# Token-stage magnitude tables: exponentials for two groups moved into PSUM and issued earlier, and the third group's scaling moved to GpSimd

A Trainium2 kernel in raw Bass, reviewed for correctness before it was run.

## The reference

~~~python
import numpy as np
import jax
import jax.numpy as jnp
def _softmax(x, axis=-1):
    return jax.nn.softmax(x, axis=axis)
def _gelu(x):
    return jax.nn.gelu(x, approximate=True)
def _silu(x):
    return jax.nn.silu(x)
def _sigmoid(x):
    return jax.nn.sigmoid(x)
def _layernorm(x, axis=-1, eps=1e-05):
    m = jnp.mean(x, axis=axis, keepdims=True)
    v = jnp.var(x, axis=axis, keepdims=True)
    return (x - m) / jnp.sqrt(v + eps)
def _scatter_add(tgt, idx, src, axis=0):
    return tgt.at[idx].add(src)
def _segment_sum(src, seg, n):
    return jax.ops.segment_sum(src, seg, n)
kernel_name = 'mk_early_fusion_d1_tok_img2048_r4_1f2298'
def setup_inputs(seed: int=0):
    np.random.seed(seed)
    _w = jnp.asarray
    def _rec_inputs():
        import jax
        import jax.numpy as jnp
        _rk = jax.random.key(seed)
        x = -0.00178296 + 0.498989 * jax.random.normal(jax.random.fold_in(_rk, 1), (8, 256, 64, 2), jnp.float32)
        txt = 1.28965e-05 + 0.02 * jax.random.normal(jax.random.fold_in(_rk, 2), (8, 128, 512), jnp.float32)
        return (x, txt)
    x, txt = _rec_inputs()
    def _L0_tok_setup():
        import jax, jax.numpy as jnp
        import numpy as np
        H, N, CCH, LLEN = (256, 64, 1, 512)
        key = jax.random.key(seed)
        k1, k2 = jax.random.split(key, 2)
        log_dt = jax.random.uniform(k1, (H,), jnp.float32, float(np.log(0.001)), float(np.log(0.1)))
        C = 0.5 * jax.random.normal(k2, (CCH, H, N, 2), jnp.float32)
        log_w_real = jnp.full((H, N), float(np.log(0.5)), jnp.float32)
        w_imag = jnp.broadcast_to(np.pi * jnp.arange(N, dtype=jnp.float32), (H, N)) + jnp.zeros((H, N), jnp.float32)
        return {'C': C, 'log_dt': log_dt, 'log_w_real': log_w_real, 'w_imag': w_imag, 'L': LLEN}
    _L0_tok_all = _L0_tok_setup()
    _L0_tok_in = {k: v for k, v in _L0_tok_all.items() if k in ('log_dt', 'log_w_real', 'w_imag')}
    del _L0_tok_all
    def _L0_attn_setup():
        import jax, jax.numpy as jnp
        import numpy as np
        B, T, D_MODEL = (4, 1024, 512)
        D_LATENT = 128
        D_COMP = 64
        THETA = 10000.0
        LN_EPS = 1e-05
        def _rope_tables(seq_len: int, dim: int):
            inv_freq = 1.0 / THETA ** (jnp.arange(0, dim, 2, dtype=jnp.float32) / dim)
            freqs = jnp.arange(seq_len, dtype=jnp.float32)[:, None] * inv_freq[None, :]
            cos = jnp.concatenate([jnp.cos(freqs), jnp.cos(freqs)], axis=-1)
            sin = jnp.concatenate([jnp.sin(freqs), jnp.sin(freqs)], axis=-1)
            return (cos, sin)
        def _rotate_half(x):
            x1, x2 = jnp.split(x, 2, axis=-1)
            return jnp.concatenate([-x2, x1], axis=-1)
        key = jax.random.key(seed)
        ks = jax.random.split(key, 8)
        s = 0.02
        return {'x': jax.random.normal(ks[0], (B, T, D_MODEL), dtype=jnp.float32), 'W_to_kv': jax.random.normal(ks[1], (D_LATENT, D_MODEL), dtype=jnp.float32) * s, 'W_compress': jax.random.normal(ks[2], (D_COMP, D_LATENT), dtype=jnp.float32) * s, 'ln_gamma': jnp.ones((D_COMP,), dtype=jnp.float32), 'ln_beta': jnp.zeros((D_COMP,), dtype=jnp.float32), 'W_q_comp': jax.random.normal(ks[3], (D_COMP, D_COMP), dtype=jnp.float32) * s, 'W_kv_comp': jax.random.normal(ks[4], (2 * D_COMP, D_COMP), dtype=jnp.float32) * s, 'W_comp2lat': jax.random.normal(ks[5], (D_LATENT, D_COMP), dtype=jnp.float32) * s, 'W_out_res': jnp.zeros((D_MODEL, D_LATENT), dtype=jnp.float32), 'b_out_res': jnp.zeros((D_MODEL,), dtype=jnp.float32)}
    _L0_attn_all = _L0_attn_setup()
    _L0_attn_in = {k: v for k, v in _L0_attn_all.items() if k in ('W_to_kv', 'W_compress', 'ln_gamma', 'ln_beta', 'W_q_comp', 'W_kv_comp', 'W_comp2lat', 'W_out_res', 'b_out_res')}
    del _L0_attn_all
    def _L0_ffn_setup():
        import jax, jax.numpy as jnp
        import numpy as np
        N_EXPERTS = 8
        TOP_K = 2
        N_GROUP = 4
        TOPK_GROUP = 2
        ROUTED_SCALE = 1.0
        def _group_limited_topk(scores):
            T, N = scores.shape
            E = N // N_GROUP
            group_scores = scores.reshape(T, N_GROUP, E).max(axis=-1)
            _, gidx = jax.lax.top_k(group_scores, TOPK_GROUP)
            gmask = jax.nn.one_hot(gidx, N_GROUP, dtype=scores.dtype).sum(1)
            smask = jnp.repeat(gmask, E, axis=1)
            masked = jnp.where(smask > 0, scores, jnp.zeros((), scores.dtype))
            topk_w, topk_i = jax.lax.top_k(masked, TOP_K)
            return (topk_w, topk_i)
        key = jax.random.key(seed)
        ks = jax.random.split(key, 8)
        B, S, H, F, FS, N = (2, 256, 512, 352, 704, N_EXPERTS)
        std = jnp.float32(0.02)
        return {'hidden_states': jax.random.normal(ks[0], (B, S, H), jnp.float32), 'gate_weight': jax.random.normal(ks[1], (N, H), jnp.float32) * std, 'gate_w': jax.random.normal(ks[2], (N, F, H), jnp.float32) * std, 'up_w': jax.random.normal(ks[3], (N, F, H), jnp.float32) * std, 'down_w': jax.random.normal(ks[4], (N, H, F), jnp.float32) * std, 'sh_gate_w': jax.random.normal(ks[5], (FS, H), jnp.float32) * std, 'sh_up_w': jax.random.normal(ks[6], (FS, H), jnp.float32) * std, 'sh_down_w': jax.random.normal(ks[7], (H, FS), jnp.float32) * std}
    _L0_ffn_all = _L0_ffn_setup()
    _L0_ffn_in = {k: v for k, v in _L0_ffn_all.items() if k in ('gate_weight', 'gate_w', 'up_w', 'down_w', 'sh_gate_w', 'sh_up_w', 'sh_down_w')}
    del _L0_ffn_all
    return {'x': x, 'txt': txt, 'L0_tok_log_dt': _L0_tok_in['log_dt'], 'L0_tok_log_w_real': _L0_tok_in['log_w_real'], 'L0_tok_w_imag': _L0_tok_in['w_imag'], 'L0_attn_W_to_kv': _L0_attn_in['W_to_kv'], 'L0_attn_W_compress': _L0_attn_in['W_compress'], 'L0_attn_ln_gamma': _L0_attn_in['ln_gamma'], 'L0_attn_ln_beta': _L0_attn_in['ln_beta'], 'L0_attn_W_q_comp': _L0_attn_in['W_q_comp'], 'L0_attn_W_kv_comp': _L0_attn_in['W_kv_comp'], 'L0_attn_W_comp2lat': _L0_attn_in['W_comp2lat'], 'L0_attn_W_out_res': _L0_attn_in['W_out_res'], 'L0_attn_b_out_res': _L0_attn_in['b_out_res'], 'L0_ffn_gate_weight': _L0_ffn_in['gate_weight'], 'L0_ffn_gate_w': _L0_ffn_in['gate_w'], 'L0_ffn_up_w': _L0_ffn_in['up_w'], 'L0_ffn_down_w': _L0_ffn_in['down_w'], 'L0_ffn_sh_gate_w': _L0_ffn_in['sh_gate_w'], 'L0_ffn_sh_up_w': _L0_ffn_in['sh_up_w'], 'L0_ffn_sh_down_w': _L0_ffn_in['sh_down_w']}
def reference(x, txt, L0_tok_log_dt, L0_tok_log_w_real, L0_tok_w_imag, L0_attn_W_to_kv, L0_attn_W_compress, L0_attn_ln_gamma, L0_attn_ln_beta, L0_attn_W_q_comp, L0_attn_W_kv_comp, L0_attn_W_comp2lat, L0_attn_W_out_res, L0_attn_b_out_res, L0_ffn_gate_weight, L0_ffn_gate_w, L0_ffn_up_w, L0_ffn_down_w, L0_ffn_sh_gate_w, L0_ffn_sh_up_w, L0_ffn_sh_down_w):
    import jax
    import jax.numpy as jnp
    def _L0_tok_ref(C, log_dt, log_w_real, w_imag, L):
        import jax, jax.numpy as jnp
        import numpy as np
        H, N, CCH, LLEN = (256, 64, 1, 512)
        dt = jnp.exp(log_dt)
        Cc = C[..., 0] + 1j * C[..., 1]
        w = -jnp.exp(log_w_real) + 1j * w_imag
        dtA = w * dt[:, None]
        K = dtA[:, :, None] * jnp.arange(L)
        Cm = Cc * (jnp.exp(dtA) - 1.0) / w
        K = jnp.einsum('chn,hnl->chl', Cm, jnp.exp(K))
        return 2 * K.real
    def _L0_attn_ref(x, W_to_kv, W_compress, ln_gamma, ln_beta, W_q_comp, W_kv_comp, W_comp2lat, W_out_res, b_out_res):
        import jax, jax.numpy as jnp
        import numpy as np
        B, T, D_MODEL = (4, 1024, 512)
        D_LATENT = 128
        D_COMP = 64
        THETA = 10000.0
        LN_EPS = 1e-05
        def _rope_tables(seq_len: int, dim: int):
            inv_freq = 1.0 / THETA ** (jnp.arange(0, dim, 2, dtype=jnp.float32) / dim)
            freqs = jnp.arange(seq_len, dtype=jnp.float32)[:, None] * inv_freq[None, :]
            cos = jnp.concatenate([jnp.cos(freqs), jnp.cos(freqs)], axis=-1)
            sin = jnp.concatenate([jnp.sin(freqs), jnp.sin(freqs)], axis=-1)
            return (cos, sin)
        def _rotate_half(x):
            x1, x2 = jnp.split(x, 2, axis=-1)
            return jnp.concatenate([-x2, x1], axis=-1)
        Bx, Tx, _ = x.shape
        dc = W_compress.shape[0]
        kv_latent = x @ W_to_kv.T
        c = kv_latent @ W_compress.T
        mu = jnp.mean(c, axis=-1, keepdims=True)
        var = jnp.mean((c - mu) ** 2, axis=-1, keepdims=True)
        ch = (c - mu) * jax.lax.rsqrt(var + LN_EPS) * ln_gamma + ln_beta
        q = ch @ W_q_comp.T
        kv = ch @ W_kv_comp.T
        k, v = jnp.split(kv, 2, axis=-1)
        cos, sin = _rope_tables(Tx, dc)
        q = q * cos + _rotate_half(q) * sin
        k = k * cos + _rotate_half(k) * sin
        scale = 1.0 / jnp.sqrt(jnp.float32(dc))
        scores = jnp.einsum('btd,bsd->bts', q, k) * scale
        causal = jnp.tril(jnp.ones((Tx, Tx), dtype=bool))
        scores = jnp.where(causal[None], scores, jnp.float32(-1e+30))
        attn = jax.nn.softmax(scores, axis=-1)
        o = jnp.einsum('bts,bsd->btd', attn, v)
        z = o @ W_comp2lat.T
        out = z @ W_to_kv + z @ W_out_res.T + b_out_res
        return out
    def _L0_ffn_ref(hidden_states, gate_weight, gate_w, up_w, down_w, sh_gate_w, sh_up_w, sh_down_w):
        import jax, jax.numpy as jnp
        import numpy as np
        N_EXPERTS = 8
        TOP_K = 2
        N_GROUP = 4
        TOPK_GROUP = 2
        ROUTED_SCALE = 1.0
        def _group_limited_topk(scores):
            T, N = scores.shape
            E = N // N_GROUP
            group_scores = scores.reshape(T, N_GROUP, E).max(axis=-1)
            _, gidx = jax.lax.top_k(group_scores, TOPK_GROUP)
            gmask = jax.nn.one_hot(gidx, N_GROUP, dtype=scores.dtype).sum(1)
            smask = jnp.repeat(gmask, E, axis=1)
            masked = jnp.where(smask > 0, scores, jnp.zeros((), scores.dtype))
            topk_w, topk_i = jax.lax.top_k(masked, TOP_K)
            return (topk_w, topk_i)
        B, S, H = hidden_states.shape
        h = hidden_states.reshape(-1, H)
        logits = h.astype(jnp.float32) @ gate_weight.astype(jnp.float32).T
        scores = jax.nn.softmax(logits, axis=-1)
        topk_w, topk_i = _group_limited_topk(scores)
        topk_w = (topk_w * ROUTED_SCALE).astype(h.dtype)
        wmat = (jax.nn.one_hot(topk_i, N_EXPERTS, dtype=topk_w.dtype) * topk_w[..., None]).sum(axis=1)
        g = jnp.einsum('th,nfh->ntf', h, gate_w)
        u = jnp.einsum('th,nfh->ntf', h, up_w)
        e = jnp.einsum('ntf,nhf->nth', jax.nn.silu(g) * u, down_w)
        routed = jnp.einsum('nth,tn->th', e, wmat)
        sg = h @ sh_gate_w.T
        su = h @ sh_up_w.T
        shared = jax.nn.silu(sg) * su @ sh_down_w.T
        return (routed + shared).reshape(B, S, H)
    h = _L0_tok_ref(x, L0_tok_log_dt, L0_tok_log_w_real, L0_tok_w_imag, 512)
    h = jnp.concatenate([h, txt], axis=1)
    h = h + _L0_attn_ref(_layernorm(h, axis=-1), L0_attn_W_to_kv, L0_attn_W_compress, L0_attn_ln_gamma, L0_attn_ln_beta, L0_attn_W_q_comp, L0_attn_W_kv_comp, L0_attn_W_comp2lat, L0_attn_W_out_res, L0_attn_b_out_res)
    h = h + _L0_ffn_ref(_layernorm(h, axis=-1), L0_ffn_gate_weight, L0_ffn_gate_w, L0_ffn_up_w, L0_ffn_down_w, L0_ffn_sh_gate_w, L0_ffn_sh_up_w, L0_ffn_sh_down_w)
    return h
_drawn_inputs = setup_inputs
def setup_inputs(seed=0):
    import zlib
    import numpy as np
    out = dict(_drawn_inputs(seed))
    spreads = {'L0_tok_log_w_real': (-0.6931471824645996, 0.2),
     'L0_attn_ln_gamma': (1.0, 0.6),
     'L0_attn_ln_beta': (0.0, 0.1),
     'L0_attn_W_out_res': (0.0, 0.1),
     'L0_attn_b_out_res': (0.0, 0.1)}
    factors = {'L0_attn_W_q_comp': 8.0}
    for name, (base, spread) in spreads.items():
        noise = np.random.default_rng([zlib.crc32(name.encode()), seed]).standard_normal(out[name].shape)
        drawn = base * np.exp(spread * noise) if base else spread * noise
        out[name] = jnp.asarray(drawn.astype(out[name].dtype))
    for name, factor in factors.items():
        out[name] = (out[name] * factor).astype(out[name].dtype)
    return out
~~~

## The kernel before

This version passed the check below.

Parts that the change does not touch are left out, as marked.

~~~python
from contextlib import ExitStack
import concourse.bass as bass
import numpy as np
from concourse import mybir
F32 = mybir.dt.float32
I32 = mybir.dt.int32
U32 = mybir.dt.uint32
F16 = mybir.dt.float16
ALU = mybir.AluOpType
ACT = mybir.ActivationFunctionType
AX = mybir.AxisListType
P = 128
B, H, N, D = 8, 256, 64, 512
TXT = 128
S = H + TXT
TB = S // P
NT = B * TB
ROWS = B * S
DC = 64
E, EG = 8, 4
F = 352
KC = D // P
FCH = [(0, P), (P, P), (2 * P, F - 2 * P)]
BLK = 2 * KC * F + len(FCH) * D
NSH = 2
NB = NSH + E
SLOT_TILES = (2 * ROWS + E * (P - 1)) // P
HALF = N
PW, AW = 64, 8
HC = 32
NCHUNK = H // HC
LN_EPS = 1e-5
SCALE = DC**-0.5
MAGIC = 1.5 * 2.0**23
TWO_PI = 2 * np.pi
NEG = -1.0e30
WORK = 8640
X_SCALE = 2.0**11
W_SCALE = 2.0**8
TOP = 2.0**15
TINY = 2.0**-60
PIECES = 8
PIECE = BLK // PIECES
EARLY_BLOCKS = B // 2
class Steps:
# ... lines 46 to 48 left out
    def at(self, name, i=0):
# ... lines 50 to 52 left out
        return (i + 1) * len(self.names) + n
    def last(self, i=0):
        return self.done if not self.looped else (i + 1) * len(self.names) + self.done
    def turn(self):
# ... lines 57 to 67 left out
EARLY, NEARLY = columns([("phase", 1), ("half_pi", 1), ("half_pi_low", 1)])
ROPE, NROPE = columns([("cos", S), ("sin", S), ("mask", P)])
LATE, NLATE = columns([
    ("ident", P), ("before", P), ("ones", P), ("rank_g", EG), ("rank_e", E), ("one_e", E), ("slot_tile", SLOT_TILES), ("token", NT), ("scan", E * NT), ("minus_half", NT), ("w_scale", 1),
])
PAR, NPAR = columns([
# ... lines 74 to 76 left out
SIN_PI = 3.1415925
LIM = 0.5 - 2e-7
# ... lines 79 to 91 left out
def rope_table():
    dim = np.arange(0, DC, 2, dtype=np.float32) / np.float32(DC)
    inv = np.float32(1.0) / np.power(np.float32(10000.0), dim, dtype=np.float32)
    ang = (np.arange(S, dtype=np.float32)[:, None] * inv[None, :]).astype(np.float64)
    cos, sin = np.cos(ang).T, np.sin(ang).T
    p = np.arange(P)[:, None]
    return fill(ROPE, NROPE, {
        "cos": np.concatenate([cos] * 4), "sin": np.concatenate([-sin, sin, -sin, sin]),
        "mask": np.where(np.arange(P)[None, :] > p, NEG, 0.0),
    })
def late_table():
    p = np.arange(P)[:, None]
    return fill(LATE, NLATE, {
# ... lines 105 to 107 left out
        "scan": np.tile(np.arange(NT) > 0, E), "minus_half": -0.5, "w_scale": W_SCALE,
# ... lines 109 to 113 left out
def build(nc, a):
    with ExitStack() as ctx:
        def sb(name, shape, dt=F32):
            return ctx.enter_context(nc.sbuf_tensor(name, shape, dt))
        def sem(name):
            return ctx.enter_context(nc.semaphore(name))
        def steps(name, names, looped=False):
            return Steps(sem(name), names, looped)
        big = sb("big", [P, NB * BLK])
        work = sb("work", [P, WORK])
        early = sb("early", [P, NEARLY])
        late = sb("late", [P, NLATE])
        gate_T = sb("gate_T", [P, KC * E])
        PS = ctx.enter_context(nc.psum_tensor("PS", [P, 8, 512], F32))
        def cut(tile, at, *dims):
            n = int(np.prod(dims))
            v = tile[:, at:at + n]
# ... lines 131 to 133 left out
            return v.rearrange(f"p ({' '.join(names)}) -> p {' '.join(names)}", **dict(zip(names, dims)))
        def ec(name):
            return early[:, EARLY[name][0]:EARLY[name][1]]
        def lc(name):
            return late[:, LATE[name][0]:LATE[name][1]]
        ident = lc("ident")
        HT0 = NB * BLK - NT * D
        htok = cut(big, HT0, NT, D)
        Q = H * AW
        Y = cut(big, 0, B * AW, P)
        G3 = 3 * Q
        COS, U, V = cut(big, 4 * Q, G3), cut(big, 7 * Q, Q), cut(big, 8 * Q, Q)
        R2 = 9 * Q + NPAR + NROPE
        SIN = cut(big, R2, G3)
        ZR, WR, B1 = (COS[:, k * Q:(k + 1) * Q] for k in range(3))
        ZI, WI_, B2 = (SIN[:, k * Q:(k + 1) * Q] for k in range(3))
        P2, G1, G2 = ([cut(big, R2 + (3 + 2 * k + u) * Q, Q) for u in range(2)] for k in range(3))
        TURN, KT = cut(big, R2 + 3 * Q, G3), cut(big, R2 + 6 * Q, G3)
        MAG, CR, CI = cut(big, 0, G3), cut(big, 3 * Q, Q), cut(big, R2 + 9 * Q, Q)
        assert R2 + 10 * Q <= NB * BLK
        SA = [cut(work, k * H, H) for k in range(16)]
        P1 = [cut(work, 16 * H + u * Q, Q) for u in range(2)]
        assert Q == HC * PW
        s_early, s_dt, s_w, s_c, s_late, s_txt = (sem(n) for n in ("s_early", "s_dt", "s_w", "s_c", "s_late", "s_txt"))
        GROUPS = range(3)
        set_v = steps("set_v", [
            "xk", "xk2", "xf", "xf2", "xnum", "xden", "xrec", "xe", "xbits", "x", "rho", "rho8", "rho64", "s", "k", "k2", "s1", "s2", "s3", "r", "r2"]
            + [f"{x}{k}" for k in "zw" for x in ("n", "m", "f")]
            + ["a2", "b2", "m2", "im2", "den", "rden", "em", "sh2", "emsh", "t2", "er", "t3", "ei", "p1", "p2", "p3", "Dr", "p4", "p5", "p6", "Di",
               "al0", "al1", "be0", "be1"]
            + [f"{x}{g}" for g in GROUPS for x in ("kt", "gt")]
            + ["A1", "A2", "B1", "U", "B2", "V"] + [f"{x}{g}" for g in GROUPS for x in ("sin", "cos")])
        set_a = steps("set_a", ["xt", "th", "sh", "ch"] + [f"t{g}" for g in GROUPS]
                      + [f"{x}{g}" for g in GROUPS for x in ("sin", "abs", "cos")] + ["mag"])
        CHUNKS = range(NCHUNK)
        tok_v = steps("tok_v", [f"{x}_{n}" for n in CHUNKS for x in (("P1", "P2", "G1") if n % 2 == 0 else ("P1", "G1"))])
        tok_g = steps("tok_g", [f"{x}_{n}" for n in CHUNKS for x in (("G2",) if n % 2 == 0 else ("P2", "G2"))])
        tok_t = steps("tok_t", [f"{x}_{n}" for n in CHUNKS for x in (("zw", "wi") if n % 2 == 0 else ("zw",))])
        tok_e = steps("tok_e", [f"ev{n}{x}" for n in CHUNKS for x in "ab"])
        tok_p = steps("tok_p", [f"mm{n}{x}" for n in CHUNKS for x in "ab"])
        tr_p = steps("tr_p", [f"bank{k}" for k in range(2 * B)])
        tr_v = steps("tr_v", [f"bank{k}" for k in range(0, 2 * B, 2)])
        tr_a = steps("tr_a", [f"bank{k}" for k in range(1, 2 * B, 2)])
        XX, XK, XF, XTH = (cut(work, k * H, 2 * H) for k in (0, 4, 6, 8))
        BASE, RHOB = cut(work, 12 * H, 3 * H), cut(work, 16 * H, 3 * H)
        DT, EW, WI, S_, KS, TH, SH, CH, RZ, RW, RHO, R, X1, X2 = (
            SA[0], SA[1], SA[2], SA[3], SA[4], SA[5], SA[6], SA[7], BASE[:, 0:H], BASE[:, H:2 * H], RHOB[:, 2 * H:3 * H], BASE[:, 2 * H:3 * H], SA[8], SA[9])
        X3, X4, X5 = SA[10], SA[11], SA[15]
        AL, BE = SH, CH
        assert 19 * H <= 16 * H + 2 * Q
        def tok_sync(sp):
            sp.dma_start(cut(work, 0, 2 * H), a["dt_w"]).then_inc(s_dt, 16)
            sp.dma_start(WI, a["w_imag"]).then_inc(s_w, 16)
            sp.dma_start(early[:], a["early"]).then_inc(s_early, 16)
            sp.dma_start(CR, a["c_real"]).then_inc(s_c, 16)
            sp.dma_start(CI, a["c_imag"]).then_inc(s_c, 16)
            sp.dma_start(late[:], a["late"]).then_inc(s_late, 16)
            attn_sync(sp)
            sp.wait_ge(tok_p.sem, tok_p.at(f"mm{NCHUNK - 1}b"))
            sp.dma_start(htok[:, 2::3, :], a["txt"]).then_inc(s_txt, 16)
        def by_8(x):
            return x.rearrange("p (h a) -> p h a", a=AW)
        def tok_scalar(act):
            act.wait_ge(set_v.sem, set_v.at("xf2"))
            act.activation(XTH, XF, ACT.Tanh, scale=0.5).then_inc(set_a.now("xt"), 1)
            act.wait_ge(set_v.sem, set_v.at("rho"))
            act.activation(TH, RHO, ACT.Tanh, scale=0.5).then_inc(set_a.now("th"), 1)
            act.wait_ge(set_v.sem, set_v.at("r2"))
            act.wait_ge(s_early, 16)
            act.activation(SH, R, ACT.Sin, scale=SIN_PI).then_inc(set_a.now("sh"), 1)
            act.activation(CH, R, ACT.Sin, scale=SIN_PI, bias=ec("half_pi_low")).then_inc(set_a.now("ch"), 1)
            act.wait_ge(set_v.sem, set_v.at("fw"))
            for g in GROUPS:
                for j in range(AW):
                    out = by_8(TURN[:, g * Q:(g + 1) * Q])[:, :, j]
                    if g == 2:
                        last = act.activation(out, R, ACT.Identity, scale=float(j), bias=ec("phase"))
                    else:
                        last = act.activation(out, (RZ, RW)[g], ACT.Copy, scale=float(j))
                last.then_inc(set_a.now(f"t{g}"), 1)
            for g in GROUPS:
                part = slice(g * Q, (g + 1) * Q)
                act.wait_ge(set_v.sem, set_v.at(f"gt{g}"))
                act.activation(SIN[:, part], KT[:, part], ACT.Sin, scale=(2 if g == 2 else -2) * SIN_PI).then_inc(set_a.now(f"sin{g}"), 1)
                act.activation(TURN[:, part], KT[:, part], ACT.Abs).then_inc(set_a.now(f"abs{g}"), 1)
                act.wait_ge(set_a.sem, set_a.at(f"abs{g}"))
                act.activation(COS[:, part], TURN[:, part], ACT.Sin, scale=-2 * SIN_PI, bias=ec("half_pi")).then_inc(set_a.now(f"cos{g}"), 1)
            for j in range(AW):
                last = act.activation(by_8(MAG)[:, :, j], RHOB, ACT.Exp, scale=float(j))
            last.then_inc(set_a.now("mag"), 1)
            def tables(n):
                if n >= 2:
                    act.wait_ge(tok_v.sem, tok_v.at(f"G1_{n - 2}"))
                act.activation(PS[:, 4 + n % 2, :].rearrange("p (g x) -> p g x", g=2),
                               COS.rearrange("p (g x) -> p g x", g=3)[:, 0:2, n * HC * 8:(n + 1) * HC * 8], ACT.Copy).then_inc(
                    tok_t.now(f"zw_{n}"), 1)
                if n % 2 == 0:
                    act.activation(PS[:, 6, 0:HC * 8], WI_[:, n * HC * 8:(n + 1) * HC * 8], ACT.Copy).then_inc(tok_t.now(f"wi_{n}"), 1)
            act.wait_ge(set_v.sem, set_v.at("cos2"))
            tables(0)
            tables(1)
            for n in CHUNKS:
                if 1 <= n < NCHUNK - 1:
                    tables(n + 1)
                for x in range(2):
                    act.wait_ge(tok_p.sem, tok_p.at(f"mm{n}{'ab'[x]}"))
                    act.activation(Y[:, :, n * 16 + x * 8:n * 16 + x * 8 + 8],
                                   PS[:, 2 * (n % 2) + x, :].rearrange("p (h c) -> p c h", h=8), ACT.Copy).then_inc(
                        tok_e.now(f"ev{n}{'ab'[x]}"), 1)
            for k in range(1, 2 * B, 2):
                act.wait_ge(tr_p.sem, tr_p.at(f"bank{k}"))
                act.activation(tr_out(k), tr_in(k), ACT.Copy).then_inc(tr_a.now(f"bank{k}"), 1)
        def tr_out(k):
            c, a0 = k // 2, (k % 2) * 4
            return htok[:, 3 * c:3 * c + 2, a0 * PW:(a0 + 4) * PW].rearrange("p t (a b) -> p t a b", b=PW)
        def tr_in(k):
            return PS[:, 4 + k % 4, :].rearrange("p (a t b) -> p t a b", a=4, t=2)
        def hc(x):
            return x.rearrange("p (h c) -> p h c", c=B)
        def grid(x):
            return x.rearrange("p (h c a) -> p h c a", c=8, a=8)
        def slow(x, n):
            return by_8(x)[:, n * HC:(n + 1) * HC, :].unsqueeze(3).broadcast_to([P, HC, 8, 8])
        def fast(x, n):
            return by_8(x)[:, n * HC:(n + 1) * HC, :].unsqueeze(2).broadcast_to([P, HC, 8, 8])
        def tok_gpsimd(pool):
            pool.wait_ge(set_v.sem, set_v.at("cos2"))
            for n in CHUNKS:
                u = n % 2
                if n >= 2:
                    pool.wait_ge(tok_p.sem, tok_p.at(f"mm{n - 2}b"))
                if u == 1:
                    pool.tensor_tensor(grid(P2[u]), slow(WI_, n), fast(B2, n), ALU.mult).then_inc(tok_g.now(f"P2_{n}"), 1)
                pool.tensor_tensor(grid(G2[u]), slow(V, n), fast(ZI, n), ALU.mult).then_inc(tok_g.now(f"G2_{n}"), 1)
        def table(bank, at):
            return PS[:, bank, at:at + HC * 8].rearrange("p (h a) -> p h a", a=8)
        def tok_vector(dve):
            v = nc.vector
            def own():
                dve.wait_ge(set_v.sem, set_v.last())
            act_done = lambda name: dve.wait_ge(set_a.sem, set_a.at(name))
            dve.wait_ge(s_dt, 16)
            v.tensor_scalar(XK, XX, 1 / np.log(2), MAGIC, ALU.mult, ALU.add).then_inc(set_v.now("xk"), 1)
            own()
            v.tensor_scalar(XK, XK, MAGIC, -126.0, ALU.subtract, ALU.max).then_inc(set_v.now("xk2"), 1)
# ... lines 279 to 281 left out
            v.scalar_tensor_tensor(XF, XK, -(np.log(2) - LN2_HIGH), XF, ALU.mult, ALU.add).then_inc(set_v.now("xf2"), 1)
            act_done("xt")
            own()
            v.tensor_scalar(XX, XTH, 1.0, None, ALU.add).then_inc(set_v.now("xnum"), 1)
# ... lines 286 to 295 left out
            own()
            v.scalar_tensor_tensor(RHO, EW, -1.0, DT, ALU.mult, ALU.mult).then_inc(set_v.now("rho"), 1)
            own()
            v.tensor_scalar(RHOB[:, H:2 * H], RHO, 8.0, None, ALU.mult).then_inc(set_v.now("rho8"), 1)
            v.tensor_scalar(RHOB[:, 0:H], RHO, 64.0, None, ALU.mult).then_inc(set_v.now("rho64"), 1)
            dve.wait_ge(s_w, 16)
            v.tensor_tensor(S_, WI, DT, ALU.mult).then_inc(set_v.now("s"), 1)
# ... lines 303 to 325 left out
            v.reciprocal(X4, X4).then_inc(set_v.now("im2"), 1)
            act_done("th")
            v.tensor_scalar(X1, TH, -1.0, 1.0, ALU.mult, ALU.add).then_inc(set_v.now("den"), 1)
            own()
            v.reciprocal(X1, X1).then_inc(set_v.now("rden"), 1)
            own()
            v.scalar_tensor_tensor(TH, TH, 2.0, X1, ALU.mult, ALU.mult).then_inc(set_v.now("em"), 1)
            act_done("ch")
            own()
            v.scalar_tensor_tensor(X1, SH, 2.0, SH, ALU.mult, ALU.mult).then_inc(set_v.now("sh2"), 1)
# ... lines 336 to 364 left out
            v.tensor_scalar(BE[HALF:P], X1[HALF:P], -1.0, None, ALU.mult).then_inc(set_v.now("be1"), 1)
            for g in GROUPS:
                part = slice(g * Q, (g + 1) * Q)
                act_done(f"t{g}")
                v.tensor_scalar(KT[:, part], TURN[:, part], MAGIC, MAGIC, ALU.add, ALU.subtract).then_inc(set_v.now(f"kt{g}"), 1)
                own()
                v.tensor_tensor(KT[:, part], KT[:, part], TURN[:, part], ALU.subtract).then_inc(set_v.now(f"gt{g}"), 1)
            dve.wait_ge(s_c, 32)
            over = lambda x: x.unsqueeze(2).broadcast_to([P, H, B])
            v.tensor_tensor(hc(U), hc(CR), over(AL), ALU.mult).then_inc(set_v.now("A1"), 1)
            v.tensor_tensor(hc(V), hc(CR), over(BE), ALU.mult).then_inc(set_v.now("A2"), 1)
            own()
            v.tensor_tensor(hc(CR), hc(CI), over(BE), ALU.mult).then_inc(set_v.now("B1"), 1)
            own()
            v.tensor_tensor(U, U, CR, ALU.add).then_inc(set_v.now("U"), 1)
            v.tensor_tensor(hc(CI), hc(CI), over(AL), ALU.mult).then_inc(set_v.now("B2"), 1)
            own()
            v.tensor_tensor(V, V, CI, ALU.subtract).then_inc(set_v.now("V"), 1)
            act_done("mag")
            for g in GROUPS:
                part = slice(g * Q, (g + 1) * Q)
                v.tensor_tensor(SIN[:, part], SIN[:, part], MAG[:, part], ALU.mult).then_inc(set_v.now(f"sin{g}"), 1)
                v.tensor_tensor(COS[:, part], COS[:, part], MAG[:, part], ALU.mult).then_inc(set_v.now(f"cos{g}"), 1)
            own()
            for n in CHUNKS:
                u = n % 2
                if n >= 2:
                    dve.wait_ge(tok_p.sem, tok_p.at(f"mm{n - 2}b"))
                dve.wait_ge(tok_t.sem, tok_t.at(f"zw_{n}"))
                v.tensor_tensor(grid(P1[u]), table(4 + u, HC * 8).unsqueeze(3).broadcast_to([P, HC, 8, 8]), fast(B1, n), ALU.mult).then_inc(
                    tok_v.now(f"P1_{n}"), 1)
                if u == 0:
                    dve.wait_ge(tok_t.sem, tok_t.at(f"wi_{n}"))
                    v.tensor_tensor(grid(P2[u]), table(6, 0).unsqueeze(3).broadcast_to([P, HC, 8, 8]), fast(B2, n), ALU.mult).then_inc(
                        tok_v.now(f"P2_{n}"), 1)
                v.tensor_tensor(grid(G1[u]), slow(U, n), table(4 + u, 0).unsqueeze(2).broadcast_to([P, HC, 8, 8]), ALU.mult).then_inc(
                    tok_v.now(f"G1_{n}"), 1)
            dve.wait_ge(s_late, 16)
            for k in range(0, 2 * B, 2):
                dve.wait_ge(tr_p.sem, tr_p.at(f"bank{k}"))
                v.tensor_copy(tr_out(k), tr_in(k)).then_inc(tr_v.now(f"bank{k}"), 1)
        def tok_tensor(pe):
            for n in CHUNKS:
# ... lines 408 to 433 left out
        def alloc(*dims):
            at = at_next[0]
            at_next[0] += int(np.prod(dims))
            assert at_next[0] <= HT0
            return cut(big, at, *dims)
        par, rope = alloc(NPAR), alloc(NROPE)
        WCC, WSUM, WO = alloc(KC, DC), alloc(D), alloc(D)
        XN = [alloc(D) for _ in range(2)]
        XNT = [alloc(D) for _ in range(2)]
        CN, CH_T, QR, KROT, TQ, TK, VS, OT = alloc(3, 2 * DC), alloc(S), alloc(S), alloc(S), alloc(S), alloc(S), alloc(3, P), alloc(S)
        PR = [alloc(6 * P) for _ in range(2)]
        PT = [alloc(6 * P) for _ in range(2)]
        CSQ = TQ.rearrange("p (a b) -> p a b", a=3)
        st_at = [0]
        def small(*dims):
            at = st_at[0]
            st_at[0] += int(np.prod(dims))
            return cut(work, at, *dims)
        ST, MEAN, RS = small(NT, 6), small(NT), small(NT)
        CSUM, CVAR, CRS = small(6), small(6), small(6)
        NMAX, NMS, SUM, RSUM = small(2, 3), small(2, 3), small(2, 3), small(2, 3)
# ... lines 455 to 458 left out
        P_AT = [0, P, 3 * P]
        T_AT = [0, 3 * P, 5 * P]
        W6 = range(6)
        PAIRS = B // 2
        s_par, s_rope = sem("s_par"), sem("s_rope")
        STAT_STEPS = ["m_sum", "m_mean", "m_dev", "m_dev2", "m_ve", "m_vo", "m_eps"]
        pre_p = steps("pre_p", ["wcc", "wo"])
        pre_v = steps("pre_v", ["wsum", "wcc", "wo"] + [f"st{k}" for k in range(6)] + STAT_STEPS)
        pre_g = steps("pre_g", ["rs", "rs_rest"])
        rest_v = steps("rest_v", [f"st{k}" for k in range(6, NT)] + STAT_STEPS)
        co_v = steps("co_v", [f"x{w}" for w in W6] + ["csum", "cn", "csq", "cvar", "ceps", "chn"], True)
        co_p = steps("co_p", ["T0", "T1"] + [x for w in range(4) for x in (f"C{w}", f"T{w + 2}")] + ["C4", "C5"], True)
        co_a = steps("co_a", [f"xT{w}" for w in W6], True)
        co_g = steps("co_g", [f"hb{w}" for w in W6] + ["crs"], True)
        OUT_STEPS = ["h0", "h1", "st0", "h2", "st1", "h3", "h4", "st2", "h5", "st3", "st4", "st5"]
        at_v = steps("at_v", ["q1", "q2", "q", "k1", "k2", "k"]
                     + [f"{x}{b}" for b in range(2) for x in ("mx0_", "mx1_", "mx2_", "nms")]
                     + [f"{x}{b}" for b in range(2) for x in ("rsum", "pn0_", "pn1_", "pn2_")]
                     + ["pt0", "pt1"] + OUT_STEPS, True)
        at_g = steps("at_g", [f"low{k}" for k in range(PIECES)], True)
        at_a = steps("at_a", ["chT", "vs", "high0", "scaled0", "high1", "scaled1"]
                     + [f"exp0_{t}" for t in range(3)] + ["high2", "scaled2"] + [f"exp1_{t}" for t in range(3)]
                     + ["high3", "scaled3", "pt0", "high4", "scaled4", "pt1", "high5", "scaled5", "oT"]
                     + [f"{x}{k}" for k in range(6, PIECES) for x in ("high", "scaled")], True)
        at_p = steps("at_p", ["ct", "q", "qr", "k", "kr", "v", "sc0", "sc1", "pt0a", "pt0b", "pt1a", "pt1b", "O0", "O1"]
                     + [f"out{w}" for w in W6], True)
        def attn_sync(sp):
# ... lines 486 to 601 left out
        def moments(dve, st, m, r, factor=None, tiles=slice(0, NT)):
            v = nc.vector
            m, r = m[:, tiles], r[:, tiles]
            v.tensor_tensor(m, ST[:, tiles, 1], ST[:, tiles, 4], ALU.add).then_inc(st.now("m_sum"), 1)
            dve.wait_ge(st.sem, st.last())
            v.tensor_scalar(m, m, 0.5, None, ALU.mult).then_inc(st.now("m_mean"), 1)
            dve.wait_ge(st.sem, st.last())
            v.tensor_tensor(r, ST[:, tiles, 1], m, ALU.subtract).then_inc(st.now("m_dev"), 1)
            dve.wait_ge(st.sem, st.last())
            v.tensor_tensor(r, r, r, ALU.mult).then_inc(st.now("m_dev2"), 1)
            dve.wait_ge(st.sem, st.last())
            v.scalar_tensor_tensor(r, ST[:, tiles, 2], 1.0 / D, r, ALU.mult, ALU.add).then_inc(st.now("m_ve"), 1)
            dve.wait_ge(st.sem, st.last())
            v.scalar_tensor_tensor(r, ST[:, tiles, 5], 1.0 / D, r, ALU.mult, ALU.add).then_inc(st.now("m_vo"), 1)
            dve.wait_ge(st.sem, st.last())
            if factor is None:
                v.tensor_scalar(r, r, LN_EPS, None, ALU.add).then_inc(st.now("m_eps"), 1)
            else:
                v.tensor_scalar(r, r, LN_EPS, factor, ALU.add, ALU.mult).then_inc(st.now("m_eps"), 1)
        def attn_vector(dve):
# ... lines 622 to 633 left out
            for t in W6:
                first_stats(pre_v, t)
            dve.wait_ge(pre_v.sem, pre_v.last())
            moments(dve, pre_v, MEAN, RS, None, slice(0, 6))
            dve.wait_ge(pre_g.sem, pre_g.at("rs"))
# ... lines 639 to 644 left out
            def norm_c(j):
                def own():
                    dve.wait_ge(co_v.sem, co_v.last(j))
                dve.wait_ge(co_p.sem, co_p.at("C5", j))
                c6 = PS[:, 2, 0:6 * DC].rearrange("p (g d) -> p g d", d=DC)
# ... lines 650 to 667 left out
            for w in W6:
                norm(0, w)
                for k in range(3):
                    first_stats(rest_v, 6 + 3 * w + k)
            dve.wait_ge(rest_v.sem, rest_v.last())
            moments(dve, rest_v, MEAN, RS, None, slice(6, NT))
            norm_c(0)
            norm_c_end(0)
            dve.wait_ge(pre_g.sem, pre_g.at("rs_rest"))
            def turn(i, ahead):
# ... lines 678 to 680 left out
                def own():
                    dve.wait_ge(at_v.sem, at_v.last(i))
                if not ahead:
                    dve.wait_ge(at_v.sem, at_v.at("st5", i - 1))
# ... lines 685 to 688 left out
                for x, bank, out, tmp in (("q", 4, QR, TQ), ("k", 6, KROT, TK)):
# ... lines 690 to 692 left out
                    else:
                        own()
                    v.tensor_tensor(out, PS[:, bank, 0:S], rc("cos"), ALU.mult).then_inc(at_v.now(x + "1"), 1)
                    dve.wait_ge(at_p.sem, at_p.at(x + "r", i))
                    v.tensor_tensor(tmp, PS[:, bank + 1, 0:S], rc("sin"), ALU.mult).then_inc(at_v.now(x + "2"), 1)
                    own()
                    v.tensor_tensor(out, out, tmp, ALU.add).then_inc(at_v.now(x), 1)
# ... lines 700 to 741 left out
        def attn_gpsimd(pool):
# ... lines 743 to 789 left out
            turn(PAIRS - 1, False)
        def part_at(i, k, part):
            return big[:].bitcast(F16)[:, bass.ds(i * (2 * BLK) + (part * BLK + k * PIECE), PIECE)]
        def attn_scalar(act):
            act.wait_ge(s_rope, 16)
# ... lines 795 to 800 left out
            def split(i, k):
                act.wait_ge(s_stage[k % 2], (i * (PIECES // 2) + (k // 2 + 1)) * 16)
                act.activation(part_at(i, k, 0), STAGE[k % 2], ACT.Copy, scale=W_SCALE).then_inc(at_a.now(f"high{k}"), 1)
                act.wait_ge(at_a.sem, at_a.at(f"high{k}", i))
                act.activation(STAGE[k % 2], STAGE[k % 2], ACT.Copy, scale=W_SCALE).then_inc(at_a.now(f"scaled{k}"), 1)
            for w in W6:
                copy_x(0, w)
            def turn(i, ahead):
# ... lines 809 to 812 left out
                act.wait_ge(at_p.sem, at_p.at("v", i - 1))
                act.activation(CH_T, PS[:, 3, 0:S], ACT.Identity, scale=pc("gamma"), bias=pc("beta")).then_inc(at_a.now("chT"), 1)
                act.wait_ge(at_p.sem, at_p.at("v", i))
                act.wait_ge(at_p.sem, at_p.at("O1", i - 1))
# ... lines 817 to 822 left out
                for bt in range(2):
                    act.wait_ge(at_v.sem, at_v.at(f"nms{bt}", i))
                    act.wait_ge(at_p.sem, at_p.at(f"pt{bt}b", i - 1))
                    for tb in range(3):
                        bank, at = (5 + 2 * bt, 0) if tb == 2 else (4 + 2 * bt, tb * P)
                        act.activation(PR[bt][:, P_AT[tb]:P_AT[tb] + (tb + 1) * P], PS[:, bank, at:at + (tb + 1) * P], ACT.Exp,
                                       scale=SCALE, bias=NMS[:, bt, tb:tb + 1], accum_out=SUM[:, bt, tb:tb + 1]).then_inc(
                            at_a.now(f"exp{bt}_{tb}"), 1)
                    if ahead:
# ... lines 832 to 851 left out
        GS, GT, GSEL = small(NT, EG), small(NT, EG), small(NT, EG)
        M0, M1, TMAX = small(NT), small(NT), small(NT)
        TOT, INCL = small(E, NT), small(E, NT)
        NTILE, TINCL, BASE = small(E), small(E), small(E)
        SL, SLT, IDX = small(2, NT), small(2, NT), small(2 * NT).bitcast(U32)
        PAY = small(2 * NT, 2)
        ident16 = small(P // 2).bitcast(F16)
        STAGE0 = small(PIECE)
        EXPT, EOFF = small(SLOT_TILES), small(SLOT_TILES).bitcast(I32)
        SLOTS = small(SLOT_TILES, 2)
        G_NUM = [small(2).bitcast(U32) for _ in range(2)]
        S_NUM = [small(2).bitcast(U32) for _ in range(2)]
        x_at = st_at[0]
        X = [small(D) for _ in range(2)]
        XT = [small(D) for _ in range(2)]
        RX, XS, RXT = ([cut(big, AT0 + (k * 4 + u) * D, D) for u in range(4)] for k in range(3))
        XS, RXT = [x.bitcast(F16) for x in XS], [x.bitcast(F16) for x in RXT]
        GATE16 = small(KC * E).bitcast(F16)
        SG = [small(F) for _ in range(2)]
        AT = [small(3 * P).bitcast(F16) for _ in range(2)]
        AC = [small(3 * P).bitcast(F16) for _ in range(2)]
        AMX, ARC = small(2), small(2)
        YO = [small(D) for _ in range(2)]
        EXPC = cut(work, sc_at, SLOT_TILES, E)
        X16, XT16 = [x.bitcast(F16) for x in X], [x.bitcast(F16) for x in XT]
        STAGE = [STAGE0, cut(work, x_at, PIECE)]
# ... lines 878 to 884 left out
        LG_TURNS = NT // 4
# ... lines 886 to 895 left out
        def lg_follows(i, u, n):
            return not isinstance(i, int) or 4 * i + u + n < NT
        mom_v = [steps(f"mom_v{k}", STAT_STEPS) for k in range(2)]
        mom_g = steps("mom_g", ["rs0", "rs1"])
        MOM = (slice(0, NT - 6), slice(NT - 6, NT))
        ro_v = steps("ro_v", [
            "lmax", "lsub", "sum", "rsum", "score", "gs"]
            + [f"{x}{k}" for k in "gh" for x in ("max_", "eq_", "rk_", "mrk_", "sel_", "out_")] + ["gsel", "ms"]
            + [f"{x}{k}" for k in "01" for x in ("max_", "eq_", "rk_", "mrk_", "sel_", "out_")] + ["sel"]
            + ["tot", "before", "incl", "nt", "nt2", "nt3", "tincl", "base", "base2", "excl", "exclb", "slot"]
            + ["p0", "r0", "p1", "r1", "t", "t2", "t3", "i56", "idx", "tok0", "tok1", "w0", "w1", "cmp", "exp", "expc", "eoff"])
        ro_a = steps("ro_a", ["exp"])
        ro_p = steps("ro_p", ["count"])
        def router_sync(sp):
            sp.wait_ge(tr_p.sem, tr_p.at(f"bank{2 * B - 1}"))
# ... lines 911 to 947 left out
        def own():
            nc.vector.wait_ge(ro_v.sem, ro_v.last())
        def did(name):
            return ro_v.now(name)
# ... lines 952 to 998 left out
        def route_counts():
# ... lines 1000 to 1016 left out
            own()
            nc.vector.tensor_scalar(BASE, BASE, float(P), None, ALU.mult).then_inc(did("base2"), 1)
        def route_slots():
            own()
# ... lines 1021 to 1031 left out
        def route_table():
# ... lines 1033 to 1038 left out
            own()
            nc.vector.tensor_scalar(SL, SL, float(SLOT_TILES), None, ALU.mult).then_inc(did("i56"), 1)
            own()
            nc.vector.scalar_tensor_tensor(IDX.rearrange("p (k t) -> p k t", k=2), SLT, 1.0 - P * SLOT_TILES, SL, ALU.mult,
# ... lines 1043 to 1053 left out
            own()
            nc.vector.tensor_scalar(EXPT[0:1], EXPT[0:1], float(E - 1), float(NSH), ALU.min, ALU.add).then_inc(did("expc"), 1)
            own()
            nc.vector.tensor_scalar(EOFF[0:1], EXPT[0:1], float(2 * BLK), None, ALU.mult).then_inc(did("eoff"), 1)
        def second_deviation(pool, k):
            pool.wait_ge(mom_v[k].sem, mom_v[k].at("m_eps"))
# ... lines 1060 to 1066 left out
        def pad_gpsimd(pool):
            for u in range(2):
                for part in range(2):
                    pool.memset(AC[u][:, part * len(FCH) * P + F:(part + 1) * len(FCH) * P], 0.0).then_inc(s_ac, 1)
            pool.dma_start(slots_d.rearrange("(p t) c -> p (t c)", p=P), a["pad"]).then_inc(s_slots0, 16)
            pool.memset(YO[0], 0.0).then_inc(s_zero, 1)
# ... lines 1073 to 1087 left out
        def router_scalar(act):
# ... lines 1089 to 1105 left out
            act.wait_ge(ro_v.sem, ro_v.at("lsub"))
            act.activation(SC, SC, ACT.Exp, scale=1 / (X_SCALE * W_SCALE)).then_inc(ro_a.now("exp"), 1)
        def router_tensor(pe):
            pe.wait_ge(at_v.sem, at_v.at("st5", PAIRS - 1))
            pe.wait_ge(s_id16, 1)
            pe.wait_ge(s_gate16, 3)
            def logits_of(i, u):
# ... lines 1113 to 1117 left out
                for c in range(KC):
                    x_high, x_low = (RXT[r][:, part * D + c * P:part * D + (c + 1) * P] for part in range(2))
                    g_high, g_low = (GATE16[:, (part * KC + c) * E:(part * KC + c + 1) * E] for part in range(2))
                    pe.matmul(out, x_high, g_high, start=(c == 0), stop=False)
                    pe.matmul(out, x_high, g_low, start=False, stop=False)
                    mm = pe.matmul(out, x_low, g_high, start=False, stop=(c == KC - 1))
                mm.then_inc(lg_logit, 1)
            def slot(i, u):
                pe.wait_ge(lg_low, i * 4 + (u + 1))
                first = isinstance(i, int) and 4 * i + u == 0
                if not (isinstance(i, int) and 4 * i + u < 2):
                    pe.wait_ge(lg_copy_high, i * 4 + (u - 1))
                    pe.wait_ge(lg_copy_low, i * 4 + (u - 1))
                for part in range(2):
                    for c in range(KC):
                        at = part * D + c * P
                        mm = pe.transpose(PS[:, 2 * part + u % 2, 0:D // 2].bitcast(F16)[:, c * P:(c + 1) * P], XS[u][:, at:at + P], ident16)
                mm.then_inc(lg_turn, 1)
                if not first:
# ... lines 1137 to 1185 left out
        XB, GB, UB, TBK, OB = 0, (1, 2), (3, 4), 5, (6, 7)
        big16 = big[:].bitcast(F16)
        def moe_tensor(pe, m, offset, x_sem, between=None):
# ... lines 1189 to 1193 left out
            def turn_x(i, t):
                pe.wait_ge(x_sem[t % 2], (i * (m.tt // 2) + (t // 2 + 1)) * 16)
                if m.from_(i, t, 1):
                    pe.wait_ge(m.xcopy, m.tile(i, t))
# ... lines 1198 to 1227 left out
            def slot(i, c):
                wo = offset(pe, i, c)
                if c % nb == 0:
                    pe.wait_ge(m.xcopy, m.tile(i, c // nb + 1))
# ... lines 1232 to 1246 left out
        def moe_scalar(act, m, split=None):
            nb = m.nb
            def copy_x(i, t):
                act.wait_ge(m.xturn, m.tile(i, t + 1))
# ... lines 1251 to 1258 left out
            def slot(i, c):
# ... lines 1260 to 1263 left out
                if m.from_(i, c, 2):
                    act.wait_ge(m.low, m.unit(i, c - 1))
                act.activation(SG[u], PS[:, GB[u], 0:F], ACT.Silu, scale=1 / (X_SCALE * W_SCALE)).then_inc(m.silu, 1)
                if m.from_(i, c, 1):
                    copy_a(i, c - 1)
# ... lines 1269 to 1271 left out
                if m.from_(i, c, 2):
                    act.wait_ge(m.aturn, m.unit(i, c - 1))
                act.activation(AC[u][:, 0:F], SG[u], ACT.Copy, scale=ARC[:, u:u + 1]).then_inc(m.high, 1)
                if split is not None:
                    split[1](act, i, c)
# ... lines 1277 to 1279 left out
        def moe_vector(dve, m, result, split=None, between=None):
# ... lines 1281 to 1307 left out
            for c in (m.head - 1, m.head):
                dve.wait_ge(m.down, m.unit(m.turns, c + 1))
                result(dve, m.turns, c)
        def split_place(i, c, part):
            at = (EARLY_BLOCKS + c // PIECES) * 2 * BLK + part * BLK + c % PIECES * PIECE
            return big16[:, bass.ds(i * (2 * BLK) + at, PIECE)]
# ... lines 1314 to 1318 left out
        def split_scalar_high(act, i, c):
            act.wait_ge(s_late_stage, (shared.unit(i, c) + 1) * 16)
            act.activation(split_place(i, c, 0), STAGE0, ACT.Copy, scale=W_SCALE).then_inc(s_split_high, 1)
        def split_vector(dve, i, c):
            dve.wait_ge(s_split_high, shared.unit(i, c) + 1)
# ... lines 1324 to 1342 left out
        def routed_result(dve, i, t):
            u = t % 2
            if routed.from_(i, t, 2):
                dve.wait_ge(s_added, routed.tile(i, t))
# ... lines 1347 to 1356 left out
        def shared_sync(sp):
            def rows_of(x, i, t):
                return x[bass.ds(i * (shared.tt * P) + t * P, P), :]
            def load_x(i, t):
                if shared.from_(i, t, 2):
                    sp.wait_ge(shared.xturn, shared.tile(i, t - 1))
# ... lines 1363 to 1367 left out
            def store(i, t):
                sp.wait_ge(shared.y, (shared.tile(i, t) + 1) * NSH)
# ... lines 1370 to 1479 left out
def declare(nc, a):
    a["h2"] = nc.dram_tensor("h2_dram", (ROWS, D), F32, kind="Internal").ap()
    a["x2"] = nc.dram_tensor("x2_dram", (ROWS + P, 2 * D), F16, kind="Internal").ap()
    a["slots"] = nc.dram_tensor("slots_dram", (SLOT_TILES * P, 2), U32, kind="Internal").ap()
    a["out"] = nc.dram_tensor("out_dram", (ROWS + P, D), F32, kind="ExternalOutput").ap()
# ... lines 1485 to 1522 left out
def kernel(**inputs):
# ... lines 1524 to 1528 left out
    a = {k: nc.dram_tensor(f"in_{k}", v.shape, mybir.dt.from_np(v.dtype), kind="ExternalInput").ap() for k, v in given.items()}
# ... lines 1530 to 1534 left out
~~~

## The change

The set-up of the token stage multiplies three sine/cosine tables by exponential magnitudes before the chunk loop. The change computes the magnitudes of the z and w groups early, into PSUM that is still idle, so ScalarE fills time in which it would wait for the range reduction. VectorE then starts multiplying the z and w groups as soon as their cosines exist, while ScalarE works on the third group. GpSimd scales the third group's `B1` and `B2` in parallel, tracked by a new step semaphore `set_g`.

~~~diff
--- before.py
+++ after.py
@@ -148,9 +148,10 @@
         ZR, WR, B1 = (COS[:, k * Q:(k + 1) * Q] for k in range(3))
         ZI, WI_, B2 = (SIN[:, k * Q:(k + 1) * Q] for k in range(3))
         P2, G1, G2 = ([cut(big, R2 + (3 + 2 * k + u) * Q, Q) for u in range(2)] for k in range(3))
         TURN, KT = cut(big, R2 + 3 * Q, G3), cut(big, R2 + 6 * Q, G3)
-        MAG, CR, CI = cut(big, 0, G3), cut(big, 3 * Q, Q), cut(big, R2 + 9 * Q, Q)
+        MAG_B, CR, CI = cut(big, 0, Q), cut(big, 3 * Q, Q), cut(big, R2 + 9 * Q, Q)
+        MAG_ZW = PS.rearrange("p b x -> p (b x)")
         assert R2 + 10 * Q <= NB * BLK
         SA = [cut(work, k * H, H) for k in range(16)]
         P1 = [cut(work, 16 * H + u * Q, Q) for u in range(2)]
         assert Q == HC * PW
@@ -161,11 +162,12 @@
             + [f"{x}{k}" for k in "zw" for x in ("n", "m", "f")]
             + ["a2", "b2", "m2", "im2", "den", "rden", "em", "sh2", "emsh", "t2", "er", "t3", "ei", "p1", "p2", "p3", "Dr", "p4", "p5", "p6", "Di",
                "al0", "al1", "be0", "be1"]
             + [f"{x}{g}" for g in GROUPS for x in ("kt", "gt")]
-            + ["A1", "A2", "B1", "U", "B2", "V"] + [f"{x}{g}" for g in GROUPS for x in ("sin", "cos")])
-        set_a = steps("set_a", ["xt", "th", "sh", "ch"] + [f"t{g}" for g in GROUPS]
-                      + [f"{x}{g}" for g in GROUPS for x in ("sin", "abs", "cos")] + ["mag"])
+            + ["A1", "A2", "B1", "U", "B2", "V"] + [f"{x}{g}" for g in range(2) for x in ("sin", "cos")])
+        set_a = steps("set_a", ["xt", "th", "mag_zw", "sh", "ch"] + [f"t{g}" for g in GROUPS]
+                      + [f"{x}{g}" for g in GROUPS for x in ("sin", "abs", "cos")] + ["mag_b"])
+        set_g = steps("set_g", ["cos2", "sin2"])
         CHUNKS = range(NCHUNK)
         tok_v = steps("tok_v", [f"{x}_{n}" for n in CHUNKS for x in (("P1", "P2", "G1") if n % 2 == 0 else ("P1", "G1"))])
         tok_g = steps("tok_g", [f"{x}_{n}" for n in CHUNKS for x in (("G2",) if n % 2 == 0 else ("P2", "G2"))])
         tok_t = steps("tok_t", [f"{x}_{n}" for n in CHUNKS for x in (("zw", "wi") if n % 2 == 0 else ("zw",))])
@@ -197,8 +199,12 @@
             act.wait_ge(set_v.sem, set_v.at("xf2"))
             act.activation(XTH, XF, ACT.Tanh, scale=0.5).then_inc(set_a.now("xt"), 1)
             act.wait_ge(set_v.sem, set_v.at("rho"))
             act.activation(TH, RHO, ACT.Tanh, scale=0.5).then_inc(set_a.now("th"), 1)
+            act.wait_ge(set_v.sem, set_v.at("rho64"))
+            for j in range(AW):
+                last = act.activation(by_8(MAG_ZW)[:, :, j], RHOB[:, 0:2 * H], ACT.Exp, scale=float(j))
+            last.then_inc(set_a.now("mag_zw"), 1)
             act.wait_ge(set_v.sem, set_v.at("r2"))
             act.wait_ge(s_early, 16)
             act.activation(SH, R, ACT.Sin, scale=SIN_PI).then_inc(set_a.now("sh"), 1)
             act.activation(CH, R, ACT.Sin, scale=SIN_PI, bias=ec("half_pi_low")).then_inc(set_a.now("ch"), 1)
@@ -218,19 +224,19 @@
                 act.activation(TURN[:, part], KT[:, part], ACT.Abs).then_inc(set_a.now(f"abs{g}"), 1)
                 act.wait_ge(set_a.sem, set_a.at(f"abs{g}"))
                 act.activation(COS[:, part], TURN[:, part], ACT.Sin, scale=-2 * SIN_PI, bias=ec("half_pi")).then_inc(set_a.now(f"cos{g}"), 1)
             for j in range(AW):
-                last = act.activation(by_8(MAG)[:, :, j], RHOB, ACT.Exp, scale=float(j))
-            last.then_inc(set_a.now("mag"), 1)
+                last = act.activation(by_8(MAG_B)[:, :, j], RHO, ACT.Exp, scale=float(j))
+            last.then_inc(set_a.now("mag_b"), 1)
             def tables(n):
                 if n >= 2:
                     act.wait_ge(tok_v.sem, tok_v.at(f"G1_{n - 2}"))
                 act.activation(PS[:, 4 + n % 2, :].rearrange("p (g x) -> p g x", g=2),
                                COS.rearrange("p (g x) -> p g x", g=3)[:, 0:2, n * HC * 8:(n + 1) * HC * 8], ACT.Copy).then_inc(
                     tok_t.now(f"zw_{n}"), 1)
                 if n % 2 == 0:
                     act.activation(PS[:, 6, 0:HC * 8], WI_[:, n * HC * 8:(n + 1) * HC * 8], ACT.Copy).then_inc(tok_t.now(f"wi_{n}"), 1)
-            act.wait_ge(set_v.sem, set_v.at("cos2"))
+            act.wait_ge(set_v.sem, set_v.at("cos1"))
             tables(0)
             tables(1)
             for n in CHUNKS:
                 if 1 <= n < NCHUNK - 1:
@@ -256,9 +262,14 @@
             return by_8(x)[:, n * HC:(n + 1) * HC, :].unsqueeze(3).broadcast_to([P, HC, 8, 8])
         def fast(x, n):
             return by_8(x)[:, n * HC:(n + 1) * HC, :].unsqueeze(2).broadcast_to([P, HC, 8, 8])
         def tok_gpsimd(pool):
-            pool.wait_ge(set_v.sem, set_v.at("cos2"))
+            pool.wait_ge(set_v.sem, set_v.at("V"))
+            pool.wait_ge(set_a.sem, set_a.at("mag_b"))
+            pool.tensor_tensor(B1, B1, MAG_B, ALU.mult).then_inc(set_g.now("cos2"), 1)
+            pool.tensor_tensor(B2, B2, MAG_B, ALU.mult).then_inc(set_g.now("sin2"), 1)
+            pool.wait_ge(set_v.sem, set_v.at("cos1"))
+            pool.wait_ge(set_g.sem, set_g.at("sin2"))
             for n in CHUNKS:
                 u = n % 2
                 if n >= 2:
                     pool.wait_ge(tok_p.sem, tok_p.at(f"mm{n - 2}b"))
@@ -379,14 +390,16 @@
             v.tensor_tensor(U, U, CR, ALU.add).then_inc(set_v.now("U"), 1)
             v.tensor_tensor(hc(CI), hc(CI), over(AL), ALU.mult).then_inc(set_v.now("B2"), 1)
             own()
             v.tensor_tensor(V, V, CI, ALU.subtract).then_inc(set_v.now("V"), 1)
-            act_done("mag")
-            for g in GROUPS:
+            act_done("mag_zw")
+            act_done("cos1")
+            for g in range(2):
                 part = slice(g * Q, (g + 1) * Q)
-                v.tensor_tensor(SIN[:, part], SIN[:, part], MAG[:, part], ALU.mult).then_inc(set_v.now(f"sin{g}"), 1)
-                v.tensor_tensor(COS[:, part], COS[:, part], MAG[:, part], ALU.mult).then_inc(set_v.now(f"cos{g}"), 1)
-            own()
+                v.tensor_tensor(SIN[:, part], SIN[:, part], MAG_ZW[:, part], ALU.mult).then_inc(set_v.now(f"sin{g}"), 1)
+                v.tensor_tensor(COS[:, part], COS[:, part], MAG_ZW[:, part], ALU.mult).then_inc(set_v.now(f"cos{g}"), 1)
+            own()
+            dve.wait_ge(set_g.sem, set_g.at("sin2"))
             for n in CHUNKS:
                 u = n % 2
                 if n >= 2:
                     dve.wait_ge(tok_p.sem, tok_p.at(f"mm{n - 2}b"))
~~~

## The check

The check is the build for the chip, then a run in the instruction-level simulator with its race detector on. The run must end, and the outputs must be finite and agree with the reference within bounds. The ways it can end:

A. it passes
B. a data race: two accesses to the same memory (SBUF, PSUM or DRAM) that nothing orders, a PSUM bank conflict among them
C. a semaphore race: a wait that different increments can meet, or an increment or clear that is not ordered with a wait and can change what the wait sees
D. deadlock or hang: instructions wait on each other for ever, whether the build finds the cycle, the simulator stops, or the run times out
E. NaN or inf turns up in an output or on the way
F. wrong values: finite, but they differ from the reference by more than the check allows
G. a read of memory that was never written or still holds another tile's data, or an access out of bounds
H. the build refuses the kernel: no space, an operand or instruction that the hardware rules do not allow, or a check of the builder such as low-precision accumulation
I. the chip stops the program with an error

## The review, before the run

**PSUM as scratch.** `MAG_ZW = PS.rearrange("p b x -> p (b x)")` is 8 × 512 = 4096 fp32, which equals 2Q with Q = 256 × 8 = 2048.
- The eight Exp activations each write 512 elements at step 8, so j = 0..7 fills every word and nothing unwritten is read.
- Elements 0..2047 come from `RHOB[:, 0:H]` (rho64) and belong to group z. Elements 2048..4095 come from rho8 and belong to group w. This is the old MAG layout.
- VectorE reads banks 0–3 for g = 0 and banks 4–7 for g = 1, after `act_done("cos1")`. That count lies above `mag_zw`, so it covers it.
- While VectorE reads, ScalarE runs group 2 and `mag_b`, which touch SBUF only.
- The next PSUM writer is `tables(0)` on banks 4 and 6, behind `set_v.at("cos1")`, the last reader of `MAG_ZW`.
- PE's chunk outputs in banks 0–3 need the chunk products, which follow `own()` at cos1.
- No two engines share a bank at once in the code shown.

**PSUM operand rules.** Output is fp32. Each VectorE multiply has one PSUM input, and the PSUM page of the Trainium skill allows one. The accesses span several banks. The skill's advanced-details page allows multi-bank reads in one instruction, and the one-bank limit is stated for matmul outputs.

**`MAG_B`, big[0:Q].** ScalarE writes it and GpSimd reads it after `set_a.at("mag_b")`. `Y` (big[0:4Q]) reuses it only at the first `ev0a`. That follows PE, which needs VectorE's P1_0, which follows VectorE's wait on `set_g.at("sin2")`. Closed.

**`B1`, `B2`.** ScalarE's cos2 and sin2 precede mag_b in the same queue. GpSimd updates both in place. VectorE waits for set_g ≥ 2, which needs both increments. GpSimd also waits on its own sin2 before reading `B2` in P2_1, so the cross-core hazard that the GPSIMD page describes does not arise.

**`RHO` under `P1[0]`.** `P1[0]` is work[16H:24H], and `RHO` is 18H:19H. `mag_b` reads RHO late. VectorE's P1_0 follows set_g sin2, which follows mag_b. `RHOB[:, 0:2H]` is read earlier than before, behind rho64, and was already preserved until the end.

**TURN/KT under P2/G1/G2.**
- G1[0] is R2+5Q, which is TURN group 2, read by ScalarE's cos2. VectorE reaches G1_0 only after set_g sin2, hence after mag_b.
- G2[0] is R2+7Q, which is KT group 1, read by sin1 and abs1 before mag_b. GpSimd waited for mag_b.
- `ZI` and `WI_` are read by GpSimd only after `set_v.at("cos1")`. `V` is covered by the same count.

**`tables()`.** It reads COS groups 0 and 1 and SIN group 1, all written by VectorE by cos1. GpSimd's concurrent write to COS[2Q:3Q] is outside that range.

**Counts and order.**
- set_a issues xt, th, mag_zw, sh, ch, t0–2, three sin/abs/cos triples, then mag_b, matching the list.
- set_v ends sin0, cos0, sin1, cos1, matching `range(2)`.
- set_g is cos2, sin2, incremented by GpSimd alone.

**Deadlock.** mag_zw waits for rho64, which VectorE issues before it waits on `th` or `ch`. mag_b waits for nothing beyond gt2. GpSimd needs V and mag_b, VectorE's cos1 needs ScalarE's cos1, and the chunk loop needs sin2. There is no cycle.

**Numerics.** The products and fp32 precision are unchanged. rho is negative, so the exponentials cannot overflow.

**Least trust.** `PS.rearrange(...)` is called on the tensor handle, while other lines index first, as in `big[:].bitcast(F16)`. The builder must accept that call and the bank-spanning strided ScalarE output. A left-out line still naming `MAG`, `set_v` "cos2" or `set_a` "mag" would also break the build. None of the lines shown does, and the old consumers of these names were all edited.

Chances: A 88%, B 3%, C 1%, D 1%, E 0.5%, F 1%, G 1%, H 4%, I 0.5%.

Forecast: A.

## The result

The version passed the check. It also gave the right result on a Trainium2 chip.

## Which parts matter

Each of these was run through the same check:

- the change without its part at lines 201 to 201 (from `act.wait_ge(set_v.sem, set_v.at("r2"))`) of the kernel before: was refused by the build ("AssertionError: ('sh', 'mag_zw') /   line 1446, in build: @block.scalar /   line 1448, in _: tok_scalar(act)")
- the change without its part at lines 232 to 232 (from `act.wait_ge(set_v.sem, set_v.at("cos2"))`) of the kernel before: was refused by the build ("ValueError: 'cos2' is not in list /   line 1450, in build: @block.scalar /   line 1452, in _: tok_scalar(act)")

## Why

The version passed with the race detector on and gave the right result on the chip. So in that run the new buffers and waits left no access unordered that the detector saw.

**PSUM as a table.** `MAG_ZW` is all of `PS`, 8 × 512 = 4096 words, which is 2Q. Eight Exp instructions each write 512 words at step 8, one for each j, so every word is written before VectorE reads it.

- VectorE waits on `act_done("cos1")`, which lies after `mag_zw` in the list of `set_a`. That count covers the write, so `act_done("mag_zw")` adds nothing.
- The next write to PSUM in the lines shown is `tables(0)`, into banks 4 and 6. It waits on `set_v.at("cos1")`, the last read of `MAG_ZW`.
- Waiting on cos0 there would let ScalarE write banks 4 and 6 while VectorE reads banks 4–7 for group w. That would be a race and a bank conflict (not run).

**The exponents.** `act.wait_ge(set_v.sem, set_v.at("rho64"))` covers both new inputs, because rho8 is issued just before rho64 on the same engine. Relying on the earlier wait on rho would leave `RHOB[:, 0:2 * H]` unordered with VectorE's writes (not run).

**The third group.** GpSimd scales `B1` and `B2` in place after `set_a.at("mag_b")`. ScalarE writes cos2 and sin2 before mag_b, so the wait covers the tables as well as `MAG_B`.

- VectorE reads `B1` and `B2` in P1_0 and P2_0, after `dve.wait_ge(set_g.sem, set_g.at("sin2"))`.
- That wait is needed for `B1` and `B2`: `tok_t` zw_0 shows that ScalarE has passed mag_b, not that GpSimd has finished. Without it VectorE could read `B1` while GpSimd writes it (not run).

**Reused storage.** `P1[0]` is work[16H:24H], and `RHO` is 18H:19H in it. mag_b reads `RHO` late, but P1_0 comes after sin2 of `set_g`, hence after mag_b.

The six buffers of `P2`, `G1` and `G2` lie on `TURN` and `KT`. The last readers of those are ScalarE's sin, abs and cos instructions, all before mag_b. The first writers come after mag_b, through `set_g` on VectorE and `set_a` on GpSimd.

**Bookkeeping.** The two runs with a part left out show the step lists being checked at the build. Without the mag_zw block, the build stopped with `AssertionError: ('sh', 'mag_zw')`, since the list expects mag_zw before sh. With the old wait on cos2 kept in `tok_scalar`, it stopped with `ValueError: 'cos2' is not in list`. The stale name and the skipped step tried here were therefore refused before any simulation.

**What is not settled.** Neither of those runs removed an ordering and still built, so no run shows what any single wait prevents. PE's program in `tok_tensor` is left out, so its first PSUM write is covered by the pass and not by a line above. No run shows how much time the change saves.

## On a chip

The version also ran right on a Trainium2 chip, but the number of runs is not given, and a bank overlap depends on timing. The PSUM page of the Trainium skill says that two engines on one bank and quadrant at once raise an error and can return wrong data; in the code, the cos1 waits keep VectorE's reads of `MAG_ZW` apart from ScalarE's writes.

## The review in hindsight

The forecast of A was right. The deciding step was to follow each reused region to its last reader and next writer with offsets: `MAG_ZW` up to `tables(0)` through cos1, and `RHO` under `P1[0]` through `set_g` and mag_b.

The review also named a leftover old step name as a way for the build to fail. The run with the old cos2 wait kept was refused for just that reason.

There is one small gap. Under "TURN/KT under P2/G1/G2" it worked out, of the six buffers, only `G1[0]` and `G2[0]`. `G2[1]`, at R2+8Q, is KT group 2, read by sin2 and abs2. That makes it the latest-read KT part, and GpSimd writes it in its second chunk. GpSimd's wait on mag_b covers it, so the conclusion stands.

## What to carry to other kernels

When idle PSUM is borrowed as a table, find the last read of the table and check that the next access to any of those banks by another engine waits for that read; by the PSUM page of the Trainium skill, two engines at once in one bank and quadrant conflict even at different addresses. When part of an in-place update moves to another engine, give it its own step count, make every reader wait on it, and recheck each buffer that shares storage with inputs now read later. Here the step lists, which assert their order, caught a missing step and an old name at the build; the two runs with a part left out show that and say nothing about the data orderings.
